# A change to a kernel

A Trainium2 kernel in Tile. Each change is traced through the code before it is run; then its result is given, and at the end why.

## The inputs

From the reference program:

~~~python
kernel_name = 'mk_adaln_d2_jaxref_r8_508d01'
~~~

The reference program's inputs, by name, type and shape:

~~~text
L0_attn_x: float32 [32, 256, 128]
L0_attn_Wq: float32 [128, 128]
L0_attn_bq: float32 [128]
L0_attn_Wk: float32 [128, 128]
L0_attn_bk: float32 [128]
L0_attn_Wv: float32 [128, 128]
L0_attn_bv: float32 [128]
L0_attn_Wo: float32 [128, 128]
L0_attn_bo: float32 [128]
L0_attn_slopes: float32 [16]
L0_ffn_router_weight: float32 [128, 16]
L0_ffn_gate_up_proj: float32 [16, 128, 128]
L0_ffn_gate_up_proj_bias: float32 [16, 128]
L0_ffn_down_proj: float32 [16, 64, 128]
L0_ffn_down_proj_bias: float32 [16, 128]
L0_c: float32 [32, 128]
L0_wmod: float32 [128, 768]
L1_attn_W_query: float32 [16, 128, 8]
L1_attn_W_key: float32 [16, 128, 8]
L1_attn_W_val: float32 [16, 128, 8]
L1_attn_W_out: float32 [16, 8, 128]
L1_ffn_router_w: float32 [16, 128]
L1_ffn_Wg: float32 [16, 128, 64]
L1_ffn_Wu: float32 [16, 128, 64]
L1_ffn_Wd: float32 [16, 64, 128]
L1_ffn_Sg: float32 [128, 256]
L1_ffn_Su: float32 [128, 256]
L1_ffn_Sd: float32 [256, 128]
L1_ffn_shared_gate_w: float32 [128, 1]
L1_c: float32 [32, 128]
L1_wmod: float32 [128, 768]
~~~

## The kernel

This version passes the check below. Parts that the changes do not touch are left out, as marked.

~~~python
import math
from contextlib import ExitStack
import concourse.bass as bass
import concourse.tile as tile
from concourse import mybir
from concourse.masks import make_identity
from concourse._compat import with_exitstack
F32 = mybir.dt.float32
U32 = mybir.dt.uint32
I32 = mybir.dt.int32
AF = mybir.ActivationFunctionType
ALU = mybir.AluOpType
AX = mybir.AxisListType
PSUM = bass.MemoryType.PSUM
B, S, D = 32, 256, 128
H, HD = 16, 8
E, FI, FS = 16, 64, 256
EPS = 1e-5
P = 128
CB = 2
CT = CB * S
NT = CT // P
NCHUNK = B // CB
NQ = S // P
G, J, R = 2, 8, 16
ST, A, W = 4, 2, 32
R_ROW, R_COL = HD, HD + 1
NPAIR = E // 2
ALPHA, LIMIT = 1.702, 7.0
CHUNKS = 2 * NCHUNK
GROUPS = ((0, 8), (8, 16), (16, 24), (24, 29), (29, 31))
LAST = CHUNKS - 1
class Group:
    def __init__(self, k):
        self.k = k
        self.first, self.end = GROUPS[k]
        self.l = self.first // NCHUNK
        self.tokens = (self.end - self.first) * CT
        self.stride = self.tokens + P
# ... lines 40 to 49 stand in the diff
@with_exitstack
def two_layers(
    ctx: ExitStack,
    tc: tile.TileContext,
    x: bass.AP,
    cT0: bass.AP,
    cT1: bass.AP,
    wmod0: bass.AP,
    wmod1: bass.AP,
    vecs: bass.AP,
    bv: bass.AP,
    sel: bass.AP,
    wq0: bass.AP,
    wk0: bass.AP,
    wv0: bass.AP,
    wo0: bass.AP,
    wr0: bass.AP,
    wg0: bass.AP,
    wu0: bass.AP,
    wd0: bass.AP,
    bd0: bass.AP,
    wq1: bass.AP,
    wk1: bass.AP,
    wv1: bass.AP,
    wo1: bass.AP,
    wr1: bass.AP,
    wg1: bass.AP,
    wu1: bass.AP,
    wd1: bass.AP,
    sg1: bass.AP,
    su1: bass.AP,
    sd1: bass.AP,
    out: bass.AP,
):
    nc = tc.nc
    scale = 1.0 / math.sqrt(HD)
    et = mybir.EngineType
    const = ctx.enter_context(tc.tile_pool(name="const", bufs=1))
    work = ctx.enter_context(tc.tile_pool(name="work", bufs=2))
    once = ctx.enter_context(tc.tile_pool(name="once", bufs=1))
    small = ctx.enter_context(tc.tile_pool(name="small", bufs=2))
    expp = ctx.enter_context(tc.tile_pool(name="expp", bufs=4))
    psc = ctx.enter_context(tc.tile_pool(name="psc", bufs=1, space=PSUM))
    ppv = ctx.enter_context(tc.tile_pool(name="ppv", bufs=1, space=PSUM))
    mm = ctx.enter_context(tc.tile_pool(name="pmm", bufs=1, space=PSUM))
    pe_ = ctx.enter_context(tc.tile_pool(name="pex", bufs=1, space=PSUM))
# ... lines 96 to 107 stand in the diff
        tc.manual_schedule(engines={et.PE, et.Activation, et.DVE, et.Pool, et.SP})
    )
    early, behind_, late = {}, {}, {}
    def plan(at, where_, f, *args):
        where_.setdefault(at, []).append((f, args))
    def place_for(name, shape):
        return const.tile(shape, F32, tag=name, name=name)
    def loaded(name, src, shape, eng=None):
        t = place_for(name, shape)
        (eng or nc.sync).dma_start(t, src)
        return t
    def loaded_at(step, name, src, shape):
        t = place_for(name, shape)
        plan(step, early, nc.sync.dma_start, t, src)
# ... lines 122 to 126 left out
    cts = [place_for(f"ct{l}", [P, B]) for l in range(2)]
# ... lines 128 to 135 left out
    for c in range(2, NCHUNK):
# ... lines 137 to 139 left out
    plan(-8, early, nc.sync.dma_start, wms[0][:, 2 * D :], wmod0[:, 2 * D :])
    wr = [loaded_at(-5, "wr0", wr0, [P, E])]
    plan(-4, early, nc.sync.dma_start, cts[1], cT1)
    plan(-3, early, nc.sync.dma_start, wms[1], wmod1)
# ... lines 144 to 148 left out
    plan(44, early, nc.sync.dma_start, wr1g[:, :E], wr1)
# ... lines 150 to 153 left out
    ident = const.tile([P, P], F32, tag="ident", name="ident")
    make_identity(nc, ident)
    mhalf = const.tile([P, NT], F32, tag="mhalf", name="mhalf")
    nc.gpsimd.memset(mhalf, -0.5)
    pos = once.tile([P, NT, FI], F32, tag="s", name="pos").rearrange("p q n -> p (q n)")
    nc.gpsimd.iota(pos, [[1, S]], base=0, channel_multiplier=0, allow_small_or_imprecise_dtypes=True)
    iota_e = const.tile([P, NT, E], F32, tag="iota_e", name="iota_e")
    vaug = [
        const.tile([P, NT, G * ST, A, W], F32, tag=f"vaug{i}", name=f"vaug{i}") for i in range(2)
    ]
    mpad = [const.tile([P, G, NQ, J, R], F32, tag=f"mpad{i}", name=f"mpad{i}") for i in range(2)]
    bqs = const.tile([P, G], F32, tag="bqs", name="bqs")
    masks = const.tile([P, A], F32, tag="masks", name="masks")
    kones = const.tile([P, A], F32, tag="kones", name="kones")
    chosen = const.tile([P, NCHUNK, NT, 2], F32, tag="chosen", name="chosen")
    rowed = const.tile([P, NCHUNK, 2, NT], F32, tag="rowed", name="rowed")
    kadd = const.tile([P, G, S], F32, tag="kadd", name="kadd")
    ones = const.tile([P, P], F32, tag="ones", name="ones")
    part = const.tile([P, 1], F32, tag="part", name="part")
    below = const.tile([P, P], F32, tag="below", name="below")
    ebase = {
# ... lines 175 to 181 stand in the diff
    aT = const.tile([FI + 1, NT, P], F32, tag="aT", name="aT")
    def constants_1():
        for i in range(2):
            nc.gpsimd.memset(mpad[i], 0.0)
        nc.vector.tensor_scalar(
            bqs, vec[:, V_BQ : V_BQ + G], scale, vec[:, V_QONE : V_QONE + 1], ALU.mult, ALU.add
        )
        nc.vector.tensor_reduce(
            masks, ident.rearrange("p (j a r) -> p a j r", a=A, r=R), AX.XY, ALU.add
        )
        nc.vector.tensor_scalar(kones, masks, vec[:, V_KONE : V_KONE + 1], None, ALU.mult)
        for g in range(G):
            nc.vector.tensor_scalar(
                kadd[:, g, :], pos, vec[:, V_SK + g : V_SK + g + 1], vec[:, V_BK + g : V_BK + g + 1], ALU.mult, ALU.add
            )
    def constants_2():
        for i in range(2):
            nc.gpsimd.memset(vaug[i], 0.0)
            for a in range(A):
                nc.gpsimd.memset(vaug[i][:, :, :, a, a * R + HD : a * R + HD + 1], 1.0)
    def constants_3():
# ... lines 203 to 211 stand in the diff
        for s_, t in ebase.items():
            nc.vector.tensor_scalar(t, iota_e, float(s_), None, ALU.mult)
        nc.vector.tensor_scalar(upto, pos[:E, :E], part[:E], None, ALU.is_ge)
        nc.vector.tensor_copy(wr1g[:, E : E + 1], vec[:, V_SG : V_SG + 1])
        for g in groups:
            nc.sync.dma_start(hs[g.k][E * g.stride :, :], empty)
    scattered = [[] for _ in groups]
    returned = [[] for _ in groups]
    def apart(ins, group, kept):
        tc.declare_no_dep(ins.ins, group=group, reason="rows of their own")
        tc.add_to_no_dep_group(group, ins.ins)
        kept.append(ins.ins)
    def behind(ins, kept):
        for k in kept:
            tc.add_manual_dep(
                ins.ins,
                k.name,
                mybir.DependencyInfo(mybir.DependencyClass.Sync, mybir.DependencyReason.DATA),
                reason="reads rows of any of them",
            )
    def per_seq(t, i):
        return t[:, i * S : (i + 1) * S]
    def of_seq(t):
        return t.rearrange("p (i n) d -> p i n d", i=CB)
    def wide_row(r):
        return r.unsqueeze(2).to_broadcast([P, CB, NT // CB, D])
    def where(C):
        return divmod(C, NCHUNK)
    def group_of(C):
        return next((g for g in groups if g.first <= C < g.end), None)
    qas, kas, krs, q2s, exs, pvs, cus, ctxs = {}, {}, {}, {}, {}, {}, {}, {}
    xns, hTs, cxs, ps, routes, sts, zts = {}, {}, {}, {}, {}, {}, {}
    gbs, bcs, wogs, hrows, places, slots, yts, cnts = {}, {}, {}, {}, {}, {}, {}, {}
    def unit(t):
        b, w = divmod(t, 4)
        C, w2 = divmod(b, CB * G)
        return C, w2 // G, w2 % G, w // 2, w % 2
    NU = CHUNKS * CB * G * 4
    AHEAD = 10
    other_homes = []
    def bank(n, name):
        return pe_.tile([P, CT], F32, tag=f"e{n}", name=name)
    def single(name):
        if other_homes:
            return bank(other_homes.pop(0), name)
        return mm.tile([P, CT], F32, tag="mm", name=name)
    mods, acts = {}, {}
    def condition(l):
        sig = small.tile([P, B], F32, tag="sig", name=f"sig{l}")
        nc.scalar.activation(sig, cts[l], AF.Tanh, scale=0.5)
        nc.vector.tensor_scalar(sig, sig, 0.5, 0.5, ALU.mult, ALU.add)
        acts[l] = small.tile([P, B], F32, tag="silu", name=f"silu{l}")
        nc.vector.tensor_tensor(acts[l], cts[l], sig, ALU.mult)
    def mod_columns(l, p):
        for k in range(2):
            nc.tensor.matmul(
                p[:, k * B : (k + 1) * B],
# ... lines 269 to 273 left out
    def keep_columns(l, p):
        mods[l] = const.tile([P, 2, B], F32, tag=f"mod{l}", name=f"mod{l}")
        nc.vector.tensor_copy(mods[l].rearrange("p k b -> p (k b)"), p[:, : 2 * B])
        nc.vector.tensor_scalar(mods[l][:, 1, :], mods[l][:, 1, :], 1.0, None, ALU.add)
    def mod_rows(l):
        def pe(p):
            nc.tensor.matmul(p[:B, : 4 * D], acts[l], wms[l][:, 2 * D : 6 * D], start=True, stop=True)
        def others(p):
            r = once.tile([P, NT, P], F32, tag="xT", name=f"r{l}")[:B]
            nc.vector.tensor_copy(r.rearrange("p k d -> p (k d)"), p[:B, : 4 * D])
            nc.vector.tensor_scalar(r[:, 2, :], r[:, 2, :], 1.0, None, ALU.add)
            t = work.tile([P, NT, D], F32, tag="yw", bufs=3, name=f"sgn{l}")[:B]
# ... lines 286 to 340 left out
    def power(C, ab):
        ve, mv = sts[C, ab]
        rstd = small.tile([P, NT], F32, tag=f"rstd{ab}", name=f"rstd_{ab}{C}")
        nc.gpsimd.tensor_tensor(rstd, ve, mhalf, ALU.pow)
        sts[C, ab] = rstd, mv
    def offset(C, ab):
        rstd, mv = sts[C, ab]
        off = small.tile([P, NT], F32, tag=f"off{ab}", name=f"off_{ab}{C}")
        nc.vector.scalar_tensor_tensor(off, mv[:, :, 0], -1.0, rstd, ALU.mult, ALU.mult)
        sts[C, ab] = off, rstd
    def norm(C, ab, n):
        l, c = where(C)
        u = f"_{ab}{C}"
# ... lines 354 to 364 left out
    def turned(xn, u):
        p = single(f"xnT{u}")
        for t in range(NT):
            nc.tensor.transpose(p[:, t * P : (t + 1) * P], xn(t), ident)
# ... lines 369 to 371 left out
    def mod_a(C):
        l, c = where(C)
        hTs[C] = once.tile([P, CT], F32, tag="hT", name=f"hT_a{C}")
# ... lines 375 to 383 left out
    def fetch_rows(C):
        l, c = where(C)
        bcs[C] = work.tile([P, CB, 3, D], F32, tag="bc", name=f"bc_{C}")
# ... lines 387 to 395 left out
    def add_bias(C):
        l, c = where(C)
        if l == 0:
            nc.vector.tensor_tensor(
                of_seq(xs[c]), of_seq(xs[c]), wide_row(gbs[C]), ALU.add
            )
    def gate_wo(C):
        l, c = where(C)
        wogs[C] = once.tile([P, CB, D], F32, tag="wog", name=f"wog_{C}")
        nc.gpsimd.tensor_tensor(
            wogs[C], wo[l].unsqueeze(1).to_broadcast([P, CB, D]), bcs[C][:, :, 0, :], ALU.mult
        )
    def h_rows(C):
        xn = xns[C, "b"]
        nc.gpsimd.tensor_tensor(of_seq(xn), of_seq(xn), wide_row(bcs[C][:, :, 2, :]), ALU.mult)
        hrows[C] = work.tile([P, NT, 2, HR], F32, tag="hrow", name=f"hrow_{C}")
        nc.gpsimd.tensor_tensor(
            hrows[C][:, :, 0, :D].rearrange("p (i n) d -> p i n d", i=CB),
            of_seq(xn),
            wide_row(bcs[C][:, :, 1, :]),
            ALU.add,
        )
# ... lines 418 to 425 stand in the diff
    def keep_h(C):
        hTs[C, "b"] = (
            once.tile([P, CT], F32, tag="kr", name=f"hT_b{C}")
            if C == LAST - 1
            else work.tile([P, CT], F32, tag="hTb", name=f"hT_b{C}")
        )
        nc.scalar.copy(hTs[C, "b"], ps["tb", C])
    def logits(C):
        l, c = where(C)
        lp = mm.tile([P, NT, E + l], F32, tag="mm", name=f"lp_{C}")
        for t in range(NT):
            nc.tensor.matmul(
                lp[:, t, :], hTs[C, "b"][:, t * P : (t + 1) * P], wr[l], start=True, stop=True
            )
        routes[C] = router(lp, C)
    def route(C):
        if C != LAST:
            next(routes[C])
    everyone = []
    def router(lp, C):
        l, c = where(C)
        u = f"_{C}"
# ... lines 448 to 454 stand in the diff
        if l == 0:
            nc.vector.tensor_copy(val, lp)
            yield
            two(0)
            yield
            two(1)
            two(2)
            yield
            two(3)
            d = small.tile([P, NT, 2], F32, tag="d", name=f"d{u}")
            nc.vector.tensor_tensor(
                d, m8[:, :, 0:2], m8[:, :, 0:1].to_broadcast([P, NT, 2]), ALU.subtract
            )
            top = small.tile([P, NT, 2], F32, tag="top", name=f"top{u}")
            nc.scalar.activation(top, d, AF.Exp)
        else:
            lg = small.tile([P, NT, E + 1], F32, tag="lg", name=f"lg{u}")
            nc.vector.tensor_copy(lg, lp)
            yield
            mx = small.tile([P, NT, 1], F32, tag="mx", name=f"mx{u}")
            nc.vector.tensor_reduce(mx[:, :, 0], lg[:, :, :E], AX.X, ALU.max)
            df = small.tile([P, NT, E], F32, tag="df", name=f"df{u}")
            nc.vector.tensor_tensor(df, lg[:, :, :E], mx.to_broadcast([P, NT, E]), ALU.subtract)
            ex = small.tile([P, NT, E], F32, tag="exr", name=f"exr{u}")
            nc.scalar.activation(ex, df, AF.Exp)
            zt = small.tile([P, NT, 1], F32, tag="zt", name=f"zt{u}")
            nc.scalar.activation(zt, lg[:, :, E : E + 1], AF.Tanh, scale=0.5)
            yield
            zts[C] = small.tile([P, NT, 1], F32, tag="z", bufs=4, name=f"z{u}")
            nc.vector.tensor_scalar(zts[C], zt, 1.0, 0.25, ALU.add, ALU.mult)
            sm = small.tile([P, NT, 1], F32, tag="sm", name=f"sm{u}")
            nc.vector.tensor_reduce(sm[:, :, 0], ex, AX.X, ALU.add)
            nc.vector.reciprocal(sm, sm)
            nc.vector.tensor_tensor(val, ex, sm.to_broadcast([P, NT, E]), ALU.mult)
            two(0)
            yield
# ... lines 491 to 494 left out
        nc.vector.tensor_copy(ix, i8[:, :, 0:2])
        yield
        rs = small.tile([P, NT, 1], F32, tag="rs", name=f"rs{u}")
        nc.vector.tensor_tensor(rs, top[:, :, 0:1], top[:, :, 1:2], ALU.add)
        nc.vector.reciprocal(rs, rs)
        nc.vector.scalar_tensor_tensor(
            hrows[C][:, :, :, H_W], top[:, :, 0:2], 0.5, rs.to_broadcast([P, NT, 2]), ALU.mult, ALU.mult
        )
        oh = small.tile([P, 2, NT, E], F32, tag="oh", name=f"oh{u}")
        for n in range(2):
            nc.vector.tensor_tensor(
                oh[:, n], iota_e, ix[:, :, n : n + 1].to_broadcast([P, NT, E]), ALU.is_equal
            )
        yield
        both = small.tile([P, NT, E], F32, tag="both", name=f"both{u}")
        if C == LAST:
            every = small.tile([P, NT, E], F32, tag="at", name=f"every{u}")
            for n, to in enumerate((every, both)):
                nc.vector.tensor_tensor(
                    to,
                    oh[:, n],
                    hrows[C][:, :, n, H_W : H_W + 1].to_broadcast([P, NT, E]),
                    ALU.mult,
                )
            nc.vector.tensor_tensor(every, every, both, ALU.add)
            everyone.append(every)
            yield
            return
        nc.gpsimd.tensor_tensor(both, oh[:, 0], oh[:, 1], ALU.add)
        cnt = small.tile([P, NT + 1, E], F32, tag="cnt", bufs=3, name=f"cnt{u}")
        if C == group_of(C).first:
# ... lines 526 to 528 left out
        for t in range(NT):
            nc.gpsimd.tensor_tensor(cnt[:, t + 1, :], cnt[:, t, :], both[:, t, :], ALU.add)
        cnts[C] = cnt
        places[C] = oh, both
        yield
    def rank(C):
        if C == LAST:
            return
        rk = mm.tile([P, NT, E], F32, tag="mm", name=f"rk_{C}")
        oh, both = places[C]
        nc.tensor.matmul(rk, below, both, start=True, stop=False)
        nc.tensor.matmul(rk, ones, cnts[C][:, :NT, :], start=False, stop=True)
        ps["rk", C] = rk
    def slot_1(C):
        if C == LAST:
            return
        at = small.tile([P, NT, E], F32, tag="at", name=f"at_{C}")
        nc.vector.tensor_tensor(at, ps["rk", C], ebase[group_of(C).stride], ALU.add)
        oh, _ = places[C]
        nc.gpsimd.tensor_tensor(oh, oh, at.unsqueeze(1).to_broadcast([P, 2, NT, E]), ALU.mult)
    def slot_2(C):
        if C == LAST:
# ... lines 551 to 557 stand in the diff
    def scatter(C, n):
        if C == LAST:
            return
        t, k = divmod(n, 2)
        g = group_of(C)
        ins = nc.gpsimd.indirect_dma_start(
            out=hs[g.k],
            out_offset=bass.IndirectOffsetOnAxis(ap=slots[C][:, k, t : t + 1], axis=0),
            in_=hrows[C][:, t, k, :],
            in_offset=None,
            bounds_check=g.rows - 1,
            oob_is_err=False,
        )
        apart(ins, f"scatter{g.k}", scattered[g.k])
    def gate_rows(C, tag="yg"):
        l, c = where(C)
        gr = once.tile([P, CB, D], F32, tag=tag, name=f"yg{C}")
        nc.sync.dma_start(
            gr, rows[l][c * CB : (c + 1) * CB, 5 * D : 6 * D].partition_broadcast(P)
        )
# ... lines 578 to 592 stand in the diff
            oh,
            oh,
            shifts[group_of(C).k].unsqueeze(1).unsqueeze(1).to_broadcast([P, 2, NT, E]),
            ALU.mult,
        )
# ... lines 598 to 656 stand in the diff
    def proj_q(C, g):
        l, c = where(C)
        ps["q", C, g] = single(f"qp_{C}_{g}")
        nc.tensor.matmul(
            ps["q", C, g], wq[l][:, g * P : (g + 1) * P], hTs[C], start=True, stop=True
        )
    def keep_q(C, g):
        l, c = where(C)
        if g == 0:
            qas[C] = work.tile([P, G, CT], F32, tag="qa", name=f"qa_{C}")
        to, of = qas[C][:, g, :], ps["q", C, g]
        if l == 0:
            nc.scalar.activation(to, of, AF.Identity, bias=bqs[:, g : g + 1], scale=scale)
        else:
            nc.scalar.mul(to, of, scale)
    def proj_k(C, g):
        l, c = where(C)
        ps["k", C, g] = single(f"kp_{C}_{g}")
# ... lines 675 to 677 left out
    def mask_k(C, g, of):
        for a in range(A):
# ... lines 680 to 686 left out
    def keep_k(C, g):
        l, c = where(C)
        if g == 0:
            kas[C] = work.tile([P, A, G, CT], F32, tag="ka", name=f"ka_{C}")
        of = ps["k", C, g]
# ... lines 692 to 694 left out
        krs[C, g] = once.tile([P, CT], F32, tag="kr", name=f"kr_{C}_{g}")
        nc.vector.tensor_tensor(
            krs[C, g].rearrange("p (i s) -> p i s", i=CB),
            of.rearrange("p (i s) -> p i s", i=CB),
            kadd[:, g : g + 1, :].to_broadcast([P, CB, S]),
            ALU.add,
        )
    def keep_k2(C, g):
        if where(C)[0] == 0:
            mask_k(C, g, krs[C, g])
    def proj_v(C):
        l, c = where(C)
# ... lines 707 to 712 left out
    def keep_v(C):
        for a in range(A):
            nc.scalar.copy(
                vaug[C % 2][:, :, :, a, a * R : a * R + HD],
                ps["v", C].rearrange("p t (g a d) -> p t g a d", a=A, d=HD)[:, :, :, a, :],
            )
    def copy_pv(C, i):
        cus[C, i] = once.tile([P, G, S], F32, tag="cu", name=f"cu_{C}_{i}")
        nc.scalar.copy(cus[C, i], pvs[C, i])
    def turn_pv(C, i):
        tp = mm.tile([P, NQ * G * J, R], F32, tag="mm", name=f"tp_{C}_{i}")
        for n in range(NQ):
            for g in range(G):
                m = (n * G + g) * J
                nc.tensor.transpose(
                    tp[:, m : m + J, :].rearrange("p j r -> p (j r)"),
                    cus[C, i][:, g, n * P : (n + 1) * P],
                    ident,
# ... lines 731 to 837 left out
        C = t // 16 + dc
# ... lines 839 to 843 left out
        C, i, s, a, half = unit(t)
# ... lines 845 to 868 left out
        C, i, s, a, half = unit(t)
# ... lines 870 to 888 left out
    def values(t, n):
        C, i, s, a, _ = unit(t)
        if s == 0 and a == 0 and n == 0:
            pvs[C, i] = ppv.tile([P, G, S], F32, tag="pv", name=f"pv_{C}_{i}")
        for j in range(ST):
            ex = exs[t if j < 2 else t - 1]
            nc.tensor.matmul(
                pvs[C, i][j * W : (j + 1) * W, s, :],
                vaug[C % 2][:, i * NQ + n, s * ST + j, a, :],
                ex[:, j % 2, n * S : (n + 1) * S],
# ... lines 899 to 901 left out
    def held(t, engine, top):
        return nc.values_load_multi_w_load_instructions(
# ... lines 904 to 907 left out
            skip_runtime_bounds_check_because="made on the chip from counts of tokens, within these bounds for any counts",
# ... lines 909 to 928 left out
    def table_jobs(g):
        k = g.k
        tn = g.tiles
        begins = once.tile([1, E], I32, tag="begins", name=f"begins{k}")
        nn = once.tile([E, 1], F32, tag="nn", name=f"nn{k}")
        nt = once.tile([E, 1], F32, tag="nt", name=f"nt{k}")
        end = once.tile([E, 1], F32, tag="end", name=f"end{k}")
        rest = once.tile([E, 1], F32, tag="rest", name=f"rest{k}")
        used = once.tile([E, TILES], F32, tag="used", name=f"used{k}")
        shift = once.tile([E, 1], F32, tag="shift1", name=f"shift_{k}")
        wide_shift = once.tile([E, P], F32, tag="wshift", name=f"wshift{k}")
        row = once.tile([1, TILES], F32, tag="row", name=f"row{k}")
        table = small.tile([1, 2, TILES], I32, tag="table", name=f"table{k}")
        def count(p):
            last = cnts[g.end - 1][:, NT, :]
            nc.tensor.matmul(p[:E, 0:1], last, ones[:, 0:1], start=True, stop=True)
            nc.tensor.matmul(p[:1, P : P + E], ones[:, 0:1], last, start=True, stop=True)
        def counted(p):
            nc.vector.tensor_tensor(begins, p[:1, P : P + E], ebase[g.stride][:1, 0, :], ALU.add)
            nc.vector.tensor_copy(nn, p[:E, 0:1])
            nc.vector.tensor_scalar(used[:, :tn], tile0[:, :tn], nn, None, ALU.is_lt)
            nc.vector.tensor_reduce(nt, used[:, :tn], AX.X, ALU.add)
            nc.vector.tensor_scalar(nt, nt, float(P), None, ALU.mult)
            for n in range(E):
                for v in held(begins[:, n : n + 1], et.SP, g.rows - P):
                    apart(
                        nc.sync.dma_start(hs[k][bass.ds(v, P), :], empty), f"scatter{k}", scattered[k]
                    )
        def add_up(p):
            nc.tensor.matmul(p[:E, 0:1], upto, nt, start=True, stop=True)
        def added_up(p):
# ... lines 960 to 975 stand in the diff
            )
            nc.vector.tensor_tensor(row[:, :tn], p[:1, tn : 2 * tn], tile0[:1, :tn], ALU.add)
            nc.vector.tensor_scalar(
# ... lines 979 to 989 stand in the diff
            (f"look{k}", look_up, looked_up),
        ]
    hl, es, bgs, xTs, gus, acs, yps, yws, pst, mids = {}, {}, {}, {}, {}, {}, {}, {}, {}, {}
    def load(g, b):
        k = g.k
        hl[k, b] = work.tile([P, NT, HR], F32, tag="hl", bufs=5, name=f"hl{k}_{b}")
        for q, v in enumerate(held(tables[k][:, 1, b * NT : (b + 1) * NT], et.SP, g.rows - P)):
            ins = nc.sync.dma_start(hl[k, b][:, q, :], hs[k][bass.ds(v, P), :])
            if b == 0 and q == 0:
                behind(ins, scattered[k])
    def load_bias(g, b):
        k = g.k
        if g.l == 0:
            bgs[k, b] = once.tile([1, NT, 2 * FI], F32, tag="bg", name=f"bg{k}_{b}")
            flat = bgt.rearrange("e n i -> (e n i)").rearrange("(o f) -> o f", o=1)
            for q, v in enumerate(held(tables[k][:, 0, b * NT : (b + 1) * NT], et.SP, (E - 1) * P)):
                nc.sync.dma_start(bgs[k, b][:, q, :], flat[:, bass.ds(v, P)])
    def turn(g, b):
        k = g.k
        es[k, b] = held(tables[k][:, 0, b * NT : (b + 1) * NT], et.PE, (E - 1) * P)
        p = bank("a", f"t{k}_{b}").rearrange("p (q n) -> p q n", q=NT)
        for q in range(NT):
            nc.tensor.transpose(p[:, q, :], hl[k, b][:, q, :D], ident)
        pst[k, b] = p
    def keep_turned(g, b):
        k = g.k
        xTs[k, b] = once.tile([P, NT, P], F32, tag="xT", name=f"xT{k}_{b}")
        nc.scalar.copy(xTs[k, b], pst[k, b])
    def up(g, b):
        k = g.k
        p = bank("a", f"gu{k}_{b}")
        gus[k, b] = p.rearrange("p (q n) -> p q n", q=NT)
        if g.l == 0:
            nc.tensor.matmul(
                p, ones[:1, :], bgs[k, b].rearrange("o q n -> o (q n)"), start=True, stop=False
            )
        for q in range(NT):
            nc.tensor.matmul(
                gus[k, b][:, q, :],
                xTs[k, b][:, q, :],
                weights[g.l][0][:, bass.ds(es[k, b][q], P)],
# ... lines 1031 to 1033 left out
    def act_1(g, b):
        k = g.k
        gate, upv = gus[k, b][:, :, :FI], gus[k, b][:, :, FI:]
        s = once.tile([P, NT, FI], F32, tag="s", name=f"s{k}_{b}")
        a_ = once.tile([P, NT, FI], F32, tag="a", name=f"a{k}_{b}")
        acs[k, b] = a_
        if g.l == 0:
            g1 = once.tile([P, NT, FI], F32, tag="g1", name=f"g1{k}_{b}")
# ... lines 1042 to 1044 left out
        else:
            nc.scalar.activation(s, gate, AF.Tanh, scale=0.5)
            nc.vector.scalar_tensor_tensor(a_, s, 1.0, gate, ALU.add, ALU.mult)
            nc.vector.tensor_tensor(a_, upv, a_, ALU.mult)
# ... lines 1049 to 1052 left out
    def act_2(g, b):
        if g.l == 0:
            k = g.k
            s, g1 = mids[k, b]
            nc.vector.scalar_tensor_tensor(g1, s, 1.0, g1, ALU.add, ALU.mult)
            nc.vector.scalar_tensor_tensor(acs[k, b], acs[k, b], 1.0, g1, ALU.add, ALU.mult)
    def turn_act(g, b):
        k = g.k
        p = bank("b", f"aT{k}_{b}").rearrange("p (q n) -> p q n", q=NT)
        for q in range(NT):
            nc.tensor.transpose(p[:FI, q, :], acs[k, b][:, q, :], ident)
# ... lines 1064 to 1066 left out
    def down(g, b):
        k = g.k
        kk = FI + 1 - g.l
        yps[k, b] = bank("b", f"y{k}_{b}").rearrange("p (q n) -> p q n", q=NT)
        for q in range(NT):
            nc.tensor.matmul(
                yps[k, b][:, q, :],
                aT[:kk, q, :],
                weights[g.l][1][:kk, bass.ds(es[k, b][q], P)],
                start=True,
                stop=True,
            )
    def weigh(g, b):
        k = g.k
        yws[k, b] = work.tile([P, NT, D], F32, tag="yw", bufs=3, name=f"yw{k}_{b}")
# ... lines 1082 to 1100 stand in the diff
            ys[k][b * CT : (b + 1) * CT, :].rearrange("(q p) d -> p q d", p=P), yws[k, b]
        )
        returned[k].append(ins.ins)
    sums, dn_ps, dn_as, dn_aT, dn_pt = [], {}, {}, {}, {}
    UNITS = [(t, part) for t in range(NT) for part in (0, 1, 2)]
    def pairs_weights():
        t = work.tile([P, G, CT], F32, tag="qa", name="wpairs")
        t = t.rearrange("p g (q d) -> p (g q) d", d=D)
        nc.sync.dma_start(t, wd1.rearrange("p (q d) -> p q d", d=D))
        sums.append(t)
    def dense_gates():
        sums.append(gate_rows(LAST, "gb"))
        sums.append(ppv.tile([P, G, S], F32, tag="pv", name="ysum").rearrange("p g (t d) -> p (g t) d", d=D))
    def dense_up(n):
        t, part = UNITS[n]
        dn_ps[n] = p = pair(n % 2, f"du{n}")
        hT = hTs[LAST, "b"][:, t * P : (t + 1) * P]
        if part < 2:
            for q in range(2):
                at = (2 * part + q) * CT
                nc.tensor.matmul(
                    p[:, q, :], hT, weights[1][0][:, at : at + CT], start=True, stop=True
# ... lines 1123 to 1126 left out
    def dense_act(n):
        t, part = UNITS[n]
        p = dn_ps[n]
        s = once.tile([P, G, S], F32, tag="cu", name=f"ds{n}").rearrange("p g s -> p (g s)")
        a_ = work.tile([P, G, S], F32, tag="q2", name=f"da{n}").rearrange("p g s -> p (g s)")
        dn_as[n] = a_
        if part < 2:
# ... lines 1134 to 1136 left out
            w = everyone[0][:, t, 8 * part : 8 * part + 8].unsqueeze(2).to_broadcast([P, 8, FI])
        else:
            gate, upv = p[:, 0, :FS], p[:, 0, FS:]
            s, a_ = s[:, :FS], a_[:, :FS]
            w = zts[LAST][:, t, :].to_broadcast([P, FS])
        nc.scalar.activation(s, gate, AF.Tanh, scale=0.5)
        nc.vector.scalar_tensor_tensor(a_, s, 1.0, gate, ALU.add, ALU.mult)
        nc.vector.tensor_tensor(a_, upv, a_, ALU.mult)
        nc.vector.tensor_tensor(a_, a_, w, ALU.mult)
    def dense_turn(n):
        m = 4 if UNITS[n][1] < 2 else 2
        dn_pt[n] = single(f"dt{n}")
        for q in range(m):
            nc.tensor.transpose(
                dn_pt[n][:, q * P : (q + 1) * P], dn_as[n][:, q * P : (q + 1) * P], ident
            )
    def dense_keep(n):
        m = 4 if UNITS[n][1] < 2 else 2
        dn_aT[n] = once.tile([P, CT], F32, tag=("ctxT", "hT")[n % 2], name=f"dT{n}")
# ... lines 1156 to 1168 left out
    def dense_add(t):
        l, c = where(LAST)
        y = work.tile([P, NT, D], F32, tag="yw", bufs=3, name=f"dy{t}")[:, 0, :]
        nc.vector.tensor_tensor(y, sums[2][:, t, :], sums[1][:, t * CB // NT, :], ALU.mult)
        nc.vector.tensor_tensor(xs[c][:, t, :], y, xs[c][:, t, :], ALU.add)
        i, n = divmod(t, NT // CB)
        nc.sync.dma_start(out[c * CB + i, n * P : (n + 1) * P, :], xs[c][:, t, :])
    sas, sgr = {}, {}
    def shared_jobs(C):
        l, c = where(C)
        hT = hTs[C, "b"]
        def gate_job(n):
            def pe(p):
                nc.tensor.matmul(p, sg[:, n * P : (n + 1) * P], hT, start=True, stop=True)
            def others(p):
                sas[C, n] = a_ = work.tile([P, CT], F32, tag="sa", name=f"sa{C}_{n}")
                nc.scalar.activation(a_, p, AF.Tanh, scale=0.5)
                nc.vector.scalar_tensor_tensor(a_, a_, 1.0, p, ALU.add, ALU.mult)
            return (f"sg{C}_{n}", pe, others)
        def up_job(n):
            def pe(p):
                nc.tensor.matmul(p, su[:, n * P : (n + 1) * P], hT, start=True, stop=True)
            def others(p):
                nc.vector.tensor_tensor(sas[C, n], p, sas[C, n], ALU.mult)
# ... lines 1193 to 1198 left out
            return (f"su{C}_{n}", pe, others)
# ... lines 1200 to 1210 left out
        def down_others(p):
            so = p.rearrange("p (t d) -> p t d", t=NT)
            o = work.tile([P, NT, D], F32, tag="sa", name=f"so_{C}")
            for t in range(NT):
                nc.vector.scalar_tensor_tensor(
                    o[:, t, :],
                    so[:, t, :],
                    zts[C][:, t, :],
                    sgr[C][:, t * CB // NT, :],
                    ALU.mult,
                    ALU.mult,
                )
            return lambda: nc.vector.tensor_tensor(xs[c], o, xs[c], ALU.add)
        return [gate_job(0), up_job(0), gate_job(1), up_job(1), (f"so{C}", down_pe, down_others)]
    done, starts = {}, {}
    free_from = 0
    for g in groups:
        base = max(16 * (g.end + 1) + (11 if g.k < 3 else 12), free_from)
        if g.k < 3:
            base += (1 - base) % 3
# ... lines 1231 to 1237 stand in the diff
                s0 = base + 2 * b
                plan(s0 - (3 if b else 2), early, load, g, b)
                back, end_ = 3, 5
            plan(s0 - 1, early, load_bias, g, b)
            plan(s0, late, turn, g, b)
            plan(s0 + 1, early, keep_turned, g, b)
            plan(s0 + 1, late, up, g, b)
            plan(s0 + 2, early, act_1, g, b)
            plan(s0 + 2, behind_, act_1b, g, b)
            plan(s0 + back, early, act_2, g, b)
            plan(s0 + back, late, turn_act, g, b)
# ... lines 1249 to 1260 stand in the diff
    plan(20, early, fetch_weights, 0)
    plan(last_of_0 + 1, early, fetch_weights, 1)
    def store(C):
        nc.sync.dma_start(
# ... lines 1265 to 1283 stand in the diff
    for n in range(len(UNITS) + 2):
        if n >= 2:
            plan(D0 + n, late, dense_down, n - 2)
            if UNITS[n - 2][1] == 2:
                plan(D0 + n + 1, early, dense_add, UNITS[n - 2][0])
        if n < len(UNITS):
            plan(D0 + n, late, dense_up, n)
            plan(D0 + n + 1, early, dense_act, n)
        if 1 <= n <= len(UNITS):
            plan(D0 + n, late, dense_turn, n - 1)
            plan(D0 + n + 1, early, dense_keep, n - 1)
    END = max(END, D0 + len(UNITS) + 4)
    for at, n in ((D0, 1), (D0 + 1, 4)):
        early.setdefault(at, [])[:0] = [(lambda: [next(routes[LAST]) for _ in range(n_)], ()) for n_ in (n,)]
    plan(D0, behind_, lambda: next(routes[LAST]))
    jobs = []
# ... lines 1300 to 1325 left out
    plan(-1, behind_, before_bias)
    plan(1, behind_, constants_3)
    plan(2, behind_, condition, 1)
    jobs.extend(
# ... lines 1330 to 1341 left out
    for t in range(-AHEAD, END):
        place = t % 16
        m2, after2 = weigh_parts(t) if 0 <= t < NU else ([], None)
# ... lines 1345 to 1351 left out
        else:
            m1, after1 = maxima_parts(t + AHEAD) if t + AHEAD < NU else ([], None)
# ... lines 1354 to 1360 left out
        for f, args in early.get(t, ()):
# ... lines 1362 to 1373 left out
        for stage in on_others_late.get(place, ()):
            if t < 0 and stage[0] is offset and t // 16 + stage[1] == 1:
                continue
            do(t, *stage)
        for f, args in behind_.get(t, ()):
            f(*args)
        if 2 <= t <= NU + 1:
            values(t // 2 * 2 - 1, t % 2)
        if place in on_pe and not (t < 0 and on_pe[place][0] is proj_v):
            do(t, *on_pe[place])
        for g in groups:
            if t == 16 * (g.end + 1) + 1:
                jobs[:0] = table_jobs(g)
        if place == 12 and NCHUNK <= t // 16 - 1 < LAST:
            jobs.extend(shared_jobs(t // 16 - 1))
        for f, args in late.get(t, ()):
            f(*args)
        if t >= 0 and jobs and (t >= NU or (t < starts[3] and t % 3 == 0)):
            for n in range(2 if t >= NU else 1):
                if n == 1 and not (jobs and name[:2] == "sg" and jobs[0][0][:2] == "su"):
                    break
                name, pe, others = jobs.pop(0)
                p = pair((t + n) % 2, name)[:, 0, :] if t >= NU else bank("a", name)
                pe(p)
                after_job.append((others, p))
    assert not jobs and not after_job
def _laid_out(d):
    import numpy as np
    f = {k: np.asarray(v) for k, v in d.items()}
    c = np.ascontiguousarray
    def heads(w):
        o = np.zeros((w.shape[0], G, J, R), np.float32)
        o[..., :HD] = w.reshape(w.shape[0], G, J, HD)
# ... lines 1407 to 1409 left out
    def at(r, v):
# ... lines 1411 to 1420 left out
    vec[:, V_SQ : V_SQ + G] = at(R_ROW, f["L0_attn_slopes"])
    vec[:, V_SK : V_SK + G] = at(R_COL, f["L0_attn_slopes"])
    vec[:, V_KONE] = at(R_ROW, np.float32(1))[:, 0]
    vec[:, V_QONE] = at(R_COL, np.float32(1))[:, 0]
# ... lines 1425 to 1464 left out
def kernel(**inputs):
# ... lines 1466 to 1471 left out
    for name, a in _laid_out(inputs).items():
        arrays[f"in_{name}_dram"] = a
        args[name] = nc.dram_tensor(
            f"in_{name}_dram", a.shape, _mybir.dt.from_np(a.dtype), kind="ExternalInput"
        ).ap()
    args["out"] = nc.dram_tensor("out_0_dram", (B, S, D), F32, kind="ExternalOutput").ap()
# ... lines 1478 to 1481 left out
~~~

## The check

Each version is built for the chip and then run in the instruction-level simulator with its race detector on. The run must end, and the outputs must be finite and agree with the reference within bounds. A version can fail by a data race, a semaphore race, a deadlock, NaN or inf, wrong values, a read of memory that it has not written, or a refusal by the build. The simulator fills memory that was never written with NaN and refuses most reads of bytes that still belong to an earlier tile. Tile gives a tile its slot at its first write; tiles of one tag take their slots in the order in which the code first writes them, while other ready work may be reordered; a deadlock over slots is found when the kernel is built. The race detector takes semaphore waits and drains, with what follows from them, as order. Queue order serves between TensorE's matmuls and transposes, except in the row-tile case below; on another engine it does not order a compute instruction's write after an earlier compute instruction's read, whatever the distance. It also counts as data races, when nothing orders them, two engines on one PSUM bank and 32-partition quadrant, reads included; two matmuls from different row tiles of one tiling mode into one bank and quadrant; and two Pool instructions in which different Q7 cores both read or both write the same 16 partitions, the cores being counted from each operand's start partition. A wait on an engine's compute instruction covers its earlier compute instructions. Most reads of SBUF or PSUM bytes last written under another tensor's name are refused, padding included.

## Change 1, to the kernel above

~~~diff
--- before.py
+++ after.py
@@ -40,10 +40,8 @@
         self.rows = E * self.stride + P
         self.tiles = 2 * self.tokens // P + E
         self.batches = self.tiles // NT
-        self.gathered = self.l == 0
-HR = D + 2
-H_W, H_ID = D, D + 1
-NOWHERE = 4 * B * S
+HR = D + 1
+H_W = D
 TILES = 2 * 8 * CT // P + E
 V_BQ, V_BK, V_SQ, V_SK, V_KONE, V_QONE, V_BO, V_BG, V_BU, V_SG = 0, 2, 4, 6, 8, 9, 10, 11, 19, 27
 NVEC = 28
@@ -96,12 +94,7 @@
     dram = ctx.enter_context(tc.tile_pool(name="dram", bufs=1, space=bass.MemoryType.DRAM))
     groups = [Group(k) for k in range(len(GROUPS))]
     hs = [dram.tile([g.rows, HR], F32, tag=f"hs{g.k}", name=f"hs{g.k}") for g in groups]
-    ys = [
-        dram.tile(
-            [P * g.tiles if g.gathered else 2 * g.tokens, D], F32, tag=f"ys{g.k}", name=f"ys{g.k}"
-        )
-        for g in groups
-    ]
+    ys = [dram.tile([P * g.tiles, D], F32, tag=f"ys{g.k}", name=f"ys{g.k}") for g in groups]
     rows = [dram.tile([B, 7 * D], F32, tag=f"rows{l}", name=f"rows{l}") for l in range(2)]
     bgt = dram.tile([E, 2, FI], F32, tag="bgt", name="bgt")
     ctx.enter_context(
@@ -175,7 +168,6 @@
         s_: const.tile([P, NT, E], F32, tag=f"ebase{s_}", name=f"ebase{s_}")
         for s_ in sorted({g.stride for g in groups})
     }
-    ids = const.tile([P, TILES // 2, 2], U32, tag="ids", name="ids")
     empty = const.tile([P, HR], F32, tag="empty", name="empty")
     tile0 = const.tile([E, TILES], F32, tag="tile0", name="tile0")
     upto = const.tile([E, E], F32, tag="upto", name="upto")
@@ -203,9 +195,7 @@
         nc.gpsimd.iota(part, [[0, 1]], base=0, channel_multiplier=1, allow_small_or_imprecise_dtypes=True)
         nc.gpsimd.memset(ones, 1.0)
         nc.gpsimd.iota(iota_e, [[0, NT], [1, E]], base=0, channel_multiplier=0, allow_small_or_imprecise_dtypes=True)
-        nc.gpsimd.iota(ids, [[2 * P, TILES // 2], [1, 2]], base=0, channel_multiplier=2)
         nc.gpsimd.memset(empty, 0.0)
-        nc.gpsimd.iota(empty.bitcast(U32)[:, H_ID:], [[0, 1]], base=NOWHERE, channel_multiplier=0)
         nc.gpsimd.iota(tile0, [[P, TILES]], base=0, channel_multiplier=0, allow_small_or_imprecise_dtypes=True)
         nc.gpsimd.memset(aT[FI : FI + 1], 2.0)
         nc.vector.tensor_scalar(below, pos[:, :P], part, None, ALU.is_gt)
@@ -418,8 +408,6 @@
     def h_twice(C):
         if C == LAST:
             return
-        at = (C - group_of(C).first) * NT
-        nc.vector.tensor_copy(hrows[C].bitcast(U32)[:, :, :, H_ID], ids[:, at : at + NT, :])
         nc.scalar.copy(hrows[C][:, :, 1, :D], hrows[C][:, :, 0, :D])
     def turn_b(C):
         ps["tb", C] = turned(lambda t: hrows[C][:, t, 0, :D], f"_b{C}")
@@ -448,7 +436,7 @@
         val = small.tile([P, NT, E], F32, tag="val", name=f"val{u}")
         m8 = small.tile([P, NT, 8], F32, tag="m8", name=f"m8{u}")
         i8 = small.tile([P, NT, 8], U32, tag="i8", name=f"i8{u}")
-        ix = chosen[:, c] if l == 0 else small.tile([P, NT, 2], F32, tag="ix", name=f"ix{u}")
+        ix = chosen[:, c]
         def two(t):
             nc.vector.max(m8[:, t, :], val[:, t, :])
             nc.vector.max_index(i8[:, t, :], m8[:, t, :], val[:, t, :])
@@ -551,7 +539,7 @@
             return
         oh, _ = places[C]
         l, c = where(C)
-        sf = rowed[:, c] if l == 0 else small.tile([P, 2, NT], F32, tag="sf", name=f"sf_{C}")
+        sf = rowed[:, c]
         nc.vector.tensor_reduce(sf, oh, AX.X, ALU.add)
         slots[C] = small.tile([P, 2, NT], U32, tag="slot", name=f"slot_{C}")
         nc.vector.tensor_copy(slots[C], sf)
@@ -578,15 +566,16 @@
         return gr
     shifts, gslots = {}, {}
     def y_slots(X):
-        C = X - NCHUNK
-        if C < 0:
-            return
+        if X >= NCHUNK:
+            find_slots(X - NCHUNK)
+    def find_slots(C):
+        l, c = where(C)
         oh = small.tile([P, 2, NT, E], F32, tag="oh2", bufs=1, name=f"oh2_{C}")
         for n in range(2):
             nc.vector.tensor_tensor(
                 oh[:, n],
                 iota_e,
-                chosen[:, C, :, n : n + 1].to_broadcast([P, NT, E]),
+                chosen[:, c, :, n : n + 1].to_broadcast([P, NT, E]),
                 ALU.is_equal,
             )
         nc.vector.tensor_tensor(
@@ -598,59 +587,38 @@
         sh = small.tile([P, 2, NT], F32, tag="sh", name=f"sh_{C}")
         nc.vector.tensor_reduce(sh, oh, AX.X, ALU.add)
         gslots[C] = small.tile([P, 2, NT], U32, tag="gslot", name=f"gslot_{C}")
-        nc.vector.tensor_tensor(gslots[C], sh, rowed[:, C], ALU.add)
-    def y_gather(X, k):
-        C = X - NCHUNK
-        if C < 0:
-            return
+        nc.vector.tensor_tensor(gslots[C], sh, rowed[:, c], ALU.add)
+    def gather(C, n):
         g = group_of(C)
-        if k == 0:
-            yts[C] = work.tile([P, NT, D], F32, tag="y", name=f"yt{C}"), gate_rows(C)
-        for t in range(NT):
-            ins = nc.gpsimd.indirect_dma_start(
-                out=yts[C][0][:, t, :],
-                out_offset=None,
-                in_=ys[g.k],
-                in_offset=bass.IndirectOffsetOnAxis(ap=gslots[C][:, k, t : t + 1], axis=0),
-                compute_op=ALU.add if k else ALU.bypass,
-            )
-            if k == 0 and t == 0:
-                behind(ins, returned[g.k])
-            yield
-    def y_fetch(C):
-        g = group_of(C)
-        r0 = 2 * (C - g.first) * CT
-        if g is groups[-1]:
-            y = work.tile([P, A, G, CT], F32, tag="ka", name=f"yt{C}").rearrange(
-                "p a g (t d) -> (a g) p t d", d=D
-            )[:2]
-        else:
-            y = [work.tile([P, NT, D], F32, tag="y", name=f"yt{C}_{k}") for k in range(2)]
-        for k in range(2):
-            ins = nc.sync.dma_start(
-                y[k],
-                ys[g.k][r0 : r0 + 2 * CT, :].rearrange("(t p k) d -> k p t d", p=P, k=2)[k],
-            )
-            if k == 0:
-                behind(ins, returned[g.k])
-        yts[C] = y[0], gate_rows(C, "wog" if C == LAST - 1 else "yg"), y[1]
-    def y_summed(C):
-        y, gr, y1 = yts[C]
-        eng = nc.vector if C >= GROUPS[-2][0] else nc.gpsimd
-        eng.tensor_tensor(y, y, y1, ALU.add)
+        k, t = divmod(n, NT)
+        if n == 0:
+            yts[C] = work.tile([P, NT, D], F32, tag="y", name=f"yt{C}")
+        ins = nc.gpsimd.indirect_dma_start(
+            out=yts[C][:, t, :],
+            out_offset=None,
+            in_=ys[g.k],
+            in_offset=bass.IndirectOffsetOnAxis(ap=gslots[C][:, k, t : t + 1], axis=0),
+            compute_op=ALU.add if k else ALU.bypass,
+        )
+        if n == 0:
+            behind(ins, returned[g.k])
+    def y_gate(C):
+        yts[C] = yts[C], gate_rows(C)
     def y_added(C):
         l, c = where(C)
-        y, gr = yts[C][:2]
+        y, gr = yts[C]
         nc.vector.tensor_tensor(of_seq(y), of_seq(y), wide_row(gr), ALU.mult)
         nc.vector.tensor_tensor(xs[c], y, xs[c], ALU.add)
-    gathers = {}
     def y_load(X, n):
         if X < NCHUNK:
             return
+        for m in range(2):
+            gather(X - NCHUNK, 2 * n + m)
         if n == 0:
-            gathers[X] = [y_gather(X, k) for k in range(2)]
-        for _ in range(2):
-            next(gathers[X][n // 2])
+            y_gate_ahead[X - NCHUNK] = gate_rows(X - NCHUNK)
+        if n == 3:
+            yts[X - NCHUNK] = yts[X - NCHUNK], y_gate_ahead[X - NCHUNK]
+    y_gate_ahead = {}
     def y_add(X):
         if X >= NCHUNK:
             y_added(X - NCHUNK)
@@ -960,16 +928,14 @@
             nc.vector.tensor_copy(end, p[:E, 0:1])
             nc.vector.tensor_scalar(rest, nt, -1.0, float(g.stride), ALU.mult, ALU.add)
             nc.vector.tensor_scalar(used[:, :tn], tile0[:, :tn], end, None, ALU.is_ge)
-            if g.gathered:
-                nc.vector.tensor_tensor(shift, end, nt, ALU.subtract)
-                nc.vector.tensor_scalar(wide_shift, ones[:E, :], shift, None, ALU.mult)
+            nc.vector.tensor_tensor(shift, end, nt, ALU.subtract)
+            nc.vector.tensor_scalar(wide_shift, ones[:E, :], shift, None, ALU.mult)
         def look_up(p):
             nc.tensor.matmul(p[:1, 0:tn], ones[:E, 0:1], used[:, :tn], start=True, stop=True)
             nc.tensor.matmul(p[:1, tn : 2 * tn], rest, used[:, :tn], start=True, stop=True)
-            if g.gathered:
-                nc.tensor.matmul(
-                    p[:, 2 * tn : 2 * tn + E], wide_shift, ident[:E, :E], start=True, stop=True
-                )
+            nc.tensor.matmul(
+                p[:, 2 * tn : 2 * tn + E], wide_shift, ident[:E, :E], start=True, stop=True
+            )
         def looked_up(p):
             nc.vector.tensor_scalar(
                 table[:, 0, :tn], p[:1, 0:tn], float(E - 1), float(P), ALU.min, ALU.mult
@@ -979,11 +945,10 @@
                 table[:, 1, :tn], row[:, :tn], float(E * g.stride), None, ALU.min
             )
             tables[k] = table
-            if g.gathered:
-                shifts[k] = small.tile([P, E], F32, tag="shift", name=f"shift{k}")
-                nc.vector.tensor_tensor(
-                    shifts[k], p[:, 2 * tn : 2 * tn + E], ebase[g.stride][:, 0, :], ALU.subtract
-                )
+            shifts[k] = small.tile([P, E], F32, tag="shift", name=f"shift{k}")
+            nc.vector.tensor_tensor(
+                shifts[k], p[:, 2 * tn : 2 * tn + E], ebase[g.stride][:, 0, :], ALU.subtract
+            )
         return [
             (f"count{k}", count, counted),
             (f"add{k}", add_up, added_up),
@@ -1082,19 +1047,6 @@
         nc.vector.tensor_tensor(
             yws[k, b], yps[k, b], hl[k, b][:, :, H_W : H_W + 1].to_broadcast([P, NT, D]), ALU.mult
         )
-    def give(g, b, q):
-        k = g.k
-        ins = nc.gpsimd.indirect_dma_start(
-            out=ys[k],
-            out_offset=bass.IndirectOffsetOnAxis(
-                ap=hl[k, b].bitcast(U32)[:, q, H_ID : H_ID + 1], axis=0
-            ),
-            in_=yws[k, b][:, q, :],
-            in_offset=None,
-            bounds_check=2 * g.tokens - 1,
-            oob_is_err=False,
-        )
-        apart(ins, f"give{k}", returned[k])
     def put(g, b):
         k = g.k
         ins = nc.sync.dma_start(
@@ -1231,7 +1183,7 @@
         starts[g.k] = base
         for b in range(g.batches):
             if g.k < 3:
-                s0 = base + 3 * (b + b // 3 if g.k == 2 else b)
+                s0 = base + 3 * b
                 plan(s0 - (5 if b else 2), early, load, g, b)
                 back, end_ = 4, 6
             else:
@@ -1249,12 +1201,9 @@
             plan(s0 + back + 1, early, keep_act, g, b)
             plan(s0 + back + 1, late, down, g, b)
             plan(s0 + end_, early, weigh, g, b)
-            if g.gathered:
-                plan(s0 + end_, behind_, put, g, b)
-            for q in range(0 if g.gathered else NT):
-                plan(s0 + end_ + ((0, 1, 1, 2) if g.k < 3 else (0, 0, 1, 1))[q], behind_, give, g, b, q)
+            plan(s0 + end_, behind_, put, g, b)
         free_from = s0 + 3
-        done[g.k] = s0 + (6 if g.gathered else 8)
+        done[g.k] = s0 + end_
         if g.l == 0:
             assert done[g.k] < 16 * (g.first + NCHUNK - 3) + 13, (g.k, done[g.k])
     last_of_0 = max(done[g.k] for g in groups if g.l == 0)
@@ -1265,19 +1214,26 @@
             out[(C - NCHUNK) * CB : (C - NCHUNK + 1) * CB].rearrange("b (t p) f -> p (b t) f", p=P),
             xs[C - NCHUNK],
         )
+    ROOM = (2, 2, 2, 1, 0, 1, 0, 1, 0, 1, 0, 2, 2, 2, 2, 2)
     END = 0
-    out_from = 0
+    at, left = 0, 0
     for g in groups:
         if g.l == 0:
             continue
-        out_from = max(out_from, done[g.k] + 1)
+        if at < done[g.k] + 2:
+            at, left = done[g.k] + 2, 0
         for C in range(g.first, g.end):
-            plan(out_from, behind_, y_fetch, C)
-            plan(out_from + 2, behind_, y_summed, C)
-            plan(out_from + 2 if C >= GROUPS[-2][0] else out_from + 3, behind_, y_added, C)
-            plan(out_from + 3 if C >= GROUPS[-2][0] else out_from + 4, behind_, store, C)
-            END = max(END, out_from + 5)
-            out_from += 1 if g is groups[-1] else 3 if C >= GROUPS[-2][0] else 4
+            plan(at, behind_, find_slots, C)
+            for n in range(8):
+                while left == 0:
+                    at += 1
+                    left = ROOM[at % 16] if at < NU else 0 if at < NU + 11 else 3
+                left -= 1
+                plan(at, behind_, gather, C, n)
+            plan(at, behind_, y_gate, C)
+            plan(at + 1, behind_, y_added, C)
+            plan(at + 2, early, store, C)
+            END = max(END, at + 3)
     plan(16 * LAST + 2, early, pairs_weights)
     D0 = 16 * (LAST + 1) + 13
     plan(D0 - 1, behind_, dense_gates)
~~~

### Trace

1. The diff, hunk by hunk.
- `gathered`, `H_ID` and `NOWHERE` go; `HR` falls from 130 to 129, so `hs`, `hrow`, `hl` and `empty` rows are 129 wide.
- `ys` is `[P * g.tiles, D]` for all five groups.
- `ids` and two Pool iotas go.
- `h_twice` loses its id write.
- `ix` is always `chosen[:, c]`, `sf` always `rowed[:, c]`.
- `y_slots` wraps `find_slots`; `gather`, `y_gate` and `y_load` replace `y_gather`, `y_fetch` and `y_summed` (tags `oh2`, `sh`, `gslot`, `y`, `yg`).
- `added_up`, `look_up` and `looked_up` compute `shift`, `wide_shift` and `shifts[k]` for every group.
- `give` goes; `put` serves every group.
- Group 2 batches are 3 steps apart; `done` is `s0 + end_`.
- Layer 1 output is planned through `ROOM`, eight gathers a chunk.

2. Row width. Does any reader still touch column 129? `H_W = D` is column 128, the last of 129. `empty` is memset whole, `scatter` sends `hrows[C][:, t, k, :]` with columns 0..127 and `H_W` written, and the only uses of `H_ID` are removed. Closed.

3. `chosen` and `rowed` now serve two layers. Could chunk 16 overwrite `chosen[:, 0]` before chunk 0 is looked up? The routing of X=16 needs its layer 1 attention, which needs `y_add(16)`, which needs the gathers whose slots `y_slots(16)` computes. Those reads come first, and the later write takes a dependency on them. Layer 1 entries are not overwritten afterwards. Closed.

4. `look_up` width. Group 2 has tokens 8*512 = 4096, tiles 64+16 = 80. Columns 160..175 are below 512, in one bank. Groups 3 and 4 have 56 and 32 tiles, ending at 128 and 80. The operands are TensorE reads of SBUF and a PSUM output; `shifts` is a VectorE read of PSUM with one PSUM operand. Legal.

5. Timing of group 2. `base = max(16*25 + 11, free_from)`. Group 1 has base 283 and last s0 340, so `free_from` is 343; base is 411, plus (1-411)%3 = 1, giving 412. Batches are 80/4 = 20, last s0 = 412+57 = 469, `done[2]` = 475. Group 3: base 492, 14 batches, last s0 518, done 523. Group 4: base max(524, 521) = 524, 8 batches, last s0 538, done 543.

6. Layer 1 plan by hand. `at` = 477, left = 0, `find_slots(16)` at 477. `NU` = 32*2*2*4 = 512. `ROOM` sums to 6+4+10 = 20. Steps 478 and 479 give 2 each; 480..495 give 20; 496..511 give 20. That is 44 gathers: chunks 16..20 entirely, and four of chunk 21. Steps 512..522 give 0. From 523 each gives 3: chunk 21 takes 3 at 523 and 1 at 524. So `find_slots(22)` is planned at 524. Chunk 22 takes 2 at 524, 3 at 525, 3 at 526, so `find_slots(23)` is planned at 526.

7. Tags `y` and `yg` in that plan. Does a gate row of chunk C meet chunk C-1's? `yg` has one buffer; `y_added(C-1)` is at at+1, and eight gathers at three a step put `y_gate(C)` at least two steps after `y_gate(C-1)`. `y` has two buffers and only chunks C-1 and C overlap. These close among layer 1 chunks. Against chunk 15 the stage table is left out; the assertion on `done` suggests use from 16*28+13 = 461, but no verdict is put on it.

8. Tag `shift`. `small` has `bufs=2`, and `shifts[k] = small.tile([P, E], F32, tag="shift", ...)` gives no count of its own. Formerly only groups 0 and 1 made such a tile; now five do. Who is live at each first write?
- `shifts[2]` is written soon after t = 16*25+1 = 401. It needs `shifts[0]` released, whose last reader is the lookup of chunk 7 for X=23, long before. Free.
- `shifts[3]` is written after 16*30+1 = 481. It needs `shifts[1]`, last read by the lookup for X=31, whose use the assertion places from about 461. Apparently free.
- `shifts[4]`: `if t == 16 * (g.end + 1) + 1` gives 16*32+1 = 513. `jobs[:0] = table_jobs(g)` puts them at the front, and with t >= NU a job leaves at 513, 514 and 515. A second job in a step needs an `sg`/`su` pair, so it does not change this. `looked_up` follows within a few steps, and has to precede `load(g, 0)` at 524-2 = 522, which reads `tables[4]`.

9. Are both buffers held at that moment? `shifts[3]` is read by `find_slots(24)` and later chunks, all after 526. `shifts[2]` is read by `find_slots(22)` at 524 and `find_slots(23)` at 526, through `shifts[group_of(C).k]`, group 2 covering 16..23. Both tiles therefore have readers later in the code than the first write of `shifts[4]`.

10. Can the lookups overtake that write? `shifts[4]` is written by `nc.vector.tensor_tensor`, and the product with `shifts` in `find_slots` begins with VectorE's `is_equal` writes into `oh2`, planned on the same engine's order. The line that multiplies is in view only by its operands, but the reduce after it, which needs it, is `nc.vector`. `tc.manual_schedule(engines={et.PE, et.Activation, et.DVE, et.Pool, et.SP})` keeps each engine in code order. The Trainium skill says VectorE's queue is strict FIFO. So the write at about 516 waits for a slot, the slot waits for `find_slots(23)` at 526, and its VectorE instructions stand behind the write. A cycle.

11. Remaining places. The store of chunk 28 falls near 544, after shared jobs end near 520. `END` exceeds the last planned step by `at + 3`. `ys` is fully written by `put` over all batches, and gathers wait on `returned` through `behind`. Nothing earlier fails.

12. Weighing: widths, banks and `chosen` reuse close. The `shift` tag needs three live tiles in two buffers, on any timing, since it follows from code order. The forecast is a slot deadlock found while the kernel is built.

Verdict before the run: it deadlocks (chance of passing: 7 in 100).

### Result

The version deadlocked.

~~~text
DeadlockException: Deadlock detected!
Tile shift4_22217 (needed by I-22218, InstTensorTensor from kernel.py::949) is waiting for a slot of tag 'shift' of pool 'small' (bufs=2); all of that tag's slots are held by shift2_16716, shift3_20733.
Tile t3_12_22251 (needed by I-22252, InstMatmult from kernel.py::977) is waiting for a slot of tag 'ea' of pool 'pex' (bufs=1); all of that tag's slots are held by gu3_11_22205.
If the tiles on a line above must be live at the same time, raise bufs= for their tag or give some of them another tag.
  line 1434, in kernel: with _tile.TileContext(nc) as tc:
~~~

## Trying a fix

Steps 8 to 10 found it: `shift4` is the write near step 516, and the two holders named, `shift2` and `shift3`, await `find_slots` calls queued behind it on VectorE. The `ea` line, `t3_12` waiting on `gu3_11`, is likely the same stall. Tag `shift` needs a third buffer.

~~~diff
--- before.py
+++ after.py
@@ -946,5 +946,5 @@
             )
             tables[k] = table
-            shifts[k] = small.tile([P, E], F32, tag="shift", name=f"shift{k}")
+            shifts[k] = small.tile([P, E], F32, tag="shift", bufs=3, name=f"shift{k}")
             nc.vector.tensor_tensor(
                 shifts[k], p[:, 2 * tn : 2 * tn + E], ebase[g.stride][:, 0, :], ALU.subtract
~~~

With three buffers `shift4` takes the slot of `shift1`, whose last lookup serves chunk 15 and stands earlier in the code, so VectorE passes on to `find_slots(22)`. The extra tile is 64 bytes a partition before padding, while the removed `ids` alone gave back 320. The remaining risk is a fault hidden behind this one, such as tag `yg`, whose other users may stand in left-out lines; the printed plan keeps successive gate rows apart. Chance of passing: 80 in 100.

The patched version passed the check.

The run passed, which confirms the slot count as the fault and that the last lookup from `shift1` does not stand behind the write of `shift4`. The stage table that places that lookup is left out, but the first message already bore the order out: with both slots held by `shift2` and `shift3`, `shift1` had been released. The worry over `yg` did not come true. The patch cures the fault, though nothing ran on a chip. It gives up 64 bytes a partition before padding; no part of the change is taken back.

## Why change 1 failed

The rule is Tile's: tiles of one tag share its `bufs` slots, and when all of them are held a later tile waits until an earlier one has had its last use. Where that use stands behind the waiting write on one engine that `tc.manual_schedule` keeps in code order, and no other slot of the tag comes free, the order has no solution. Before the change `if g.gathered:`, with `self.gathered = self.l == 0`, let only groups 0 and 1 make a `shift` tile, so two slots served.

On a chip. The build stops while the instructions are being ordered, so no program exists and nothing reaches a chip.

The trace in hindsight. Steps 8 to 10 decided it; the counts 477, 44 gathers, 524 and 526 recount correctly.
Step 10, "in view only by its operands": false, since the printed kernel has `nc.vector.tensor_tensor(` directly before those operands. The VectorE order inferred from the reduce is thus printed.
Step 11, "exceeds the last planned step by `at + 3`": false. The last plan is at + 2 and `END` is at + 3, so it exceeds by 1.
Step 12, "on any timing": this holds for the engines' run times, but not for other planned steps, which set the code order; with `find_slots(23)` before 513, `shift2` would have had its last reader before the write.
Step 11's "near 520" for the shared jobs rests on left-out queue lines, and the time in steps 7 and 8 for the last layer 0 lookup rests on the assertion. The first run settles that `shift3` got a slot; the patched version shows that a third slot is enough for `shift4`.

To carry over. When a tile once made for some groups is made for all, list for each new write under its tag the older tiles whose last readers are held up behind that write on an engine kept in code order, and see that their count stays below the tag's `bufs`.
